# A change to a kernel

A Trainium2 kernel in raw Bass. Each change is traced through the code before it is run; then its result is given, and at the end why.

## The inputs

From the reference program:

~~~python
kernel_name = 'mk_gnn_preln_d4_gnn_r8_ad1e23'
~~~

The reference program's inputs, by name, type and shape:

~~~text
x: float32 [6250, 128]
src: int32 [106250]
dst: int32 [106250]
edge_attr_128: float32 [106250, 128]
edge_attr_16: float32 [106250, 16]
edge_attr_32: float32 [106250, 32]
edge_weight: float32 [106250]
L0_gnn_w_in: float32 [128, 64]
L0_gnn_b_in: float32 [64]
L0_gnn_w_f1: float32 [32, 64]
L0_gnn_b_f1: float32 [64]
L0_gnn_w_f2: float32 [64, 64]
L0_gnn_b_f2: float32 [64]
L0_gnn_w_o1: float32 [64, 128]
L0_gnn_b_o1: float32 [128]
L0_gnn_w_o2: float32 [128, 128]
L0_gnn_b_o2: float32 [128]
L1_gnn_W: float32 [128, 128]
L1_gnn_b: float32 [128]
L2_gnn_Wq: float32 [128, 128]
L2_gnn_Wk: float32 [128, 128]
L2_gnn_Wv: float32 [128, 128]
L2_gnn_Wek: float32 [128, 128]
L2_gnn_Wev: float32 [128, 128]
L2_gnn_W_exp: float32 [8, 8]
L2_gnn_W_out: float32 [128, 128]
L3_gnn_We1: float32 [16, 256]
L3_gnn_be1: float32 [256]
L3_gnn_We2: float32 [256, 128]
L3_gnn_be2: float32 [128]
L3_gnn_eps: float32 [1]
L3_gnn_Wm1: float32 [128, 256]
L3_gnn_bm1: float32 [256]
L3_gnn_g1: float32 [256]
L3_gnn_b1: float32 [256]
L3_gnn_m1: float32 [256]
L3_gnn_v1: float32 [256]
L3_gnn_Wm2: float32 [256, 128]
L3_gnn_bm2: float32 [128]
L3_gnn_g2: float32 [128]
L3_gnn_b2: float32 [128]
L3_gnn_m2: float32 [128]
L3_gnn_v2: float32 [128]
~~~

## The kernel

This version passes the check below. Parts that the changes do not touch are left out, as marked.

~~~python
from contextlib import ExitStack
import concourse.bass as bass
from concourse import mybir
F32 = mybir.dt.float32
I32 = mybir.dt.int32
I16 = mybir.dt.int16
BF16 = mybir.dt.bfloat16
ALU = mybir.AluOpType
ACT = mybir.ActivationFunctionType
AX_X = mybir.AxisListType.X
DVE = mybir.EngineType.DVE
PE = mybir.EngineType.PE
P = 128
N = 6250
E = 106250
D = 128
NB = -(-N // P)
NR = NB * P
NW = NR + P
G = 8
GE = G * P
T = -(-E // (2 * GE)) * 2 * G
NG = T // G
EP = T * P
R = 7
NI = NB // R
assert NI * R == NB and N < NR
T2 = -(-((EP + NB * (P - 1)) // P) // (2 * G)) * 2 * G
NG2 = T2 // G
# ... lines 30 to 33 left out
F0 = 64
XM = 2 * D
XS = XM + F0
XR = XS + 2
H = 8
# ... lines 39 to 44 left out
def load_values(nc, engine, ap, top):
    return nc.values_load_multi_w_load_instructions(
        ap, engines=(engine,), min_val=0, max_val=top, skip_runtime_bounds_check_because=IN_RANGE)[1]
class Space:
# ... lines 49 to 56 left out
    def sb(self, name, shape, dt=F32):
        return self.ctx.enter_context(self.nc.sbuf_tensor(f"{self.tag}_{name}", shape, dt))
    def ps(self, name, shape, dt=F32):
        return self.ctx.enter_context(self.nc.psum_tensor(f"{self.tag}_{name}", shape, dt))
# ... lines 61 to 151 left out
def histograms(nc, K, Dr, A, s):
    NC = -(-T // P)
# ... lines 154 to 157 left out
    blk_f, rel = s.sb("blk_f", [1, NC * P]), s.sb("rel", [P, T])
    w, rest = s.sb("w", [P, T, 2]), s.sb("rest", [P, T, 2])
    w3 = s.sb("w3", [P, T, 2, 3], BF16)
    parts = s.sb("parts", [P, T, 6])
# ... lines 162 to 171 left out
    firsts = s.sb("firsts", [1, NG2, 1])
    order, placed, wiped, loaded = s.sem("order"), s.sem("placed"), s.sem("wiped"), s.sem("loaded")
# ... lines 174 to 176 left out
    deg_kept, split, tick = s.sem("deg_kept"), s.sem("split"), s.sem("tick")
    blk_row, blk_ready, weights, tiles_ready, tiles_hot, tiles_read = (s.sem(n) for n in ("blk_row", "blk", "weights", "tiles", "tiles_hot", "tiles_read"))
    summed, chain, off_done, root, zeroed, by_tile_ready, turned_ps, turned_ready = (
        s.sem(n) for n in ("summed", "chain", "off", "root", "zeroed", "by_tile", "turned_ps", "turned"))
# ... lines 181 to 356 left out
def rows_of_ends(nc, K, Dr, s):
# ... lines 358 to 362 left out
    first_ready, low_ready, src_ready, t_ready, s_ready, o_ready, c_ready, kept, o_kept, stored = (
        s.sem(n) for n in ("first", "low", "src", "t", "s", "o", "c", "kept", "o_kept", "stored"))
# ... lines 365 to 442 left out
def nodes_before_filter(nc, K, Dr, s):
    hs, hT = s.sb("h", [P, 2, R, D]), s.sb("hT", [P, 2, R * D])
    h_in, none = s.sb("h_in", [P, 2, R, 3, F0], BF16), s.sb("none", [P, 3, F0], BF16)
# ... lines 446 to 452 left out
    h_ready, turned, copied, projected, y_ready, kept, tick, biases, filled, b_ready, b_split, moved, none_ready, own_ready = (
        s.sem(n) for n in ("h_ready", "turned", "copied", "projected", "y", "kept", "tick", "biases", "filled", "b", "b_split", "moved", "none", "own"))
    stored = [s.sem("stored0"), s.sem("stored1")]
    with nc.Block() as block:
# ... lines 457 to 488 left out
        def _(dve):
            def copy(i):
                dve.wait_ge(turned, i + 1)
                if i > 1:
                    dve.wait_ge(projected, i - 1)
                nc.vector.tensor_copy(hT[:, i % 2], p_t[i % 2][:, 0:R * D]).then_inc(copied, 1)
# ... lines 495 to 530 left out
def filter_edges(nc, K, Dr, A, s):
    L = 4
    C = G + 1
# ... lines 534 to 540 left out
    sp = s.sb("softplus", [P, GE // 2])
# ... lines 542 to 549 left out
    before, among = s.sb("before", [P, 2, G]), s.sb("among", [P, 2, G])
    ones16 = s.sb("ones16", [P, P], BF16)
    pos = s.sb("pos", [P, L, G], I32)
    rows = s.sb("rows", [P, 2, G, XR])
# ... lines 554 to 558 left out
    landed = [s.sem(f"landed{q}") for q in range(L)]
    near_landed = [s.sem(f"near{q}") for q in range(L)]
    scattered = [K.soft[0:2], K.soft[2:4]]
    K.soft_count = [NG // 2 * (G // 2) * 16] * 4
    (z_ready, sp_ready, w_ready, ws_ready, dhot_ready, hd_ready, hot_ready, loT_ready, new_ready, place_ready, first_ready,
     pos_ready, rows_ready, tick, chain, a_mag, a_exp, among_ready, picked_ready, before_ready, start16) = (
# ... lines 565 to 568 left out
    with nc.Block() as block:
        @block.sync
        def _(sp_):
            def load(g, q):
                first = load_values(nc, mybir.EngineType.SP, K.dst_i[0:1, bass.ds(g * G, G)], N)
                edges = bass.ds(g * GE, GE)
                for c in range(2):
                    nc.sync.dma_start(aT[32 * c:32 * c + 32, q, :], A["attr32T"][:, bass.ds(g * GE + c * (GE // 2), GE // 2)]).then_inc(landed[q], 16)
                nc.sync.dma_start(dst_b[:, q, :], Dr.dst16[:, edges].broadcast_to([P, GE])).then_inc(landed[q], 16)
                nc.sync.dma_start(src_b[:, q, :], Dr.src16[:, edges].broadcast_to([P, GE])).then_inc(landed[q], 16)
                nc.sync.dma_start(lo_b[:, q, :], Dr.lo16[:, edges].broadcast_to([P, GE])).then_inc(landed[q], 16)
                for j in range(G):
                    nc.sync.dma_start(near[:, q, j, :], Dr.h_in[bass.ds(first[j], P), :]).then_inc(near_landed[q], 16)
                nc.sync.dma_start(attr[:, q, :], A["attr128T"][:, edges]).then_inc(landed[q], 16)
# ... lines 583 to 599 left out
        def _(pe):
# ... lines 601 to 622 left out
            def targets(g, q, near_loads):
# ... lines 624 to 627 left out
                for j in range(G):
                    hot = dhot[:, q % 2, j * P:(j + 1) * P]
# ... lines 630 to 632 left out
            def group(g, q, near_loads, loads, last):
                h = q % 2
                pe.wait_ge(loT_ready, g + 1)
                pe.wait_ge(place_ready, g + 1)
                pe.wait_ge(picked_ready, g + 1)
                pe.sem_inc(tick, 1)
                for j in range(G):
                    to, of = p_first[:, j * NB:(j + 1) * NB], loT[:, h, j * P:(j + 1) * P]
                    nc.tensor.matmul(to, of, most[:, h, :, j], start=True, stop=False)
                    mm = nc.tensor.matmul(to, of, left[:, h, :, j], start=False, stop=True)
                mm.then_inc(first_ready, 1)
                if not last:
                    sources(g + 1, 1 - h)
                attributes(g, q, 0)
                targets(g, q, near_loads)
                attributes(g, q, 1)
                pe.wait_ge(sp_ready, g + 2)
                pe.wait_ge(ws_ready, g + 2)
                pe.sem_inc(tick, 1)
                nc.tensor.matmul(p_w[:].rearrange("p j c f -> p (j c f)"), ones16[0:F0, :], K.b_f2g[0:F0, :], start=True, stop=False, skip_group_check=True)
                for j in range(4):
                    mm = nc.tensor.matmul(p_w[:, j].rearrange("p c f -> p (c f)"), sp[:, j * P:(j + 1) * P], K.w_f2[:], start=False, stop=(j == 3), skip_group_check=True)
                mm.then_inc(w_ready, 2)
                if not last:
                    filter_first(g + 1, (q + 1) % L, loads)
# ... lines 658 to 665 left out
        def _(act):
# ... lines 667 to 678 left out
            def group(g, q, last, uses):
                h = q % 2
                for c in range(4):
                    if uses is not None and c % 2 == 0:
                        act.wait_ge(scattered[h][c // 2], uses * 16 * (G // 2))
                        act.sem_inc(tick, 1)
                    act.wait_ge(attr_ps, 4 * g + c + 1)
                    nc.scalar.copy(rows[:, h, 2 * c:2 * c + 2, 0:XM], p_attr[:, c % 2]).then_inc(attr_kept, 1)
                act.wait_ge(w_ready, 2 * g + 6)
                act.wait_ge(rows_ready, g + 1)
                act.sem_inc(tick, 1)
                for j in range(G):
                    ins = nc.scalar.activation(ws[:, h, j, :], p_w[:, j % 4, j // 4, :], ACT.Copy, scale=K.ew[:, bass.ds(g * G + j, 1)])
                ins.then_inc(ws_ready, 1)
                if not last:
                    softplus(g + 1, 1 - h)
# ... lines 695 to 704 left out
        def _(dve):
# ... lines 706 to 711 left out
            nc.vector.memset(carried[:, :, 1:C], 1.0).then_inc(start16, 1)
# ... lines 713 to 716 left out
            def source_hots(g, h):
# ... lines 718 to 720 left out
                nc.vector.tensor_tensor(out=oh_lo[:, h], in0=K.lane16[:].unsqueeze(1).broadcast_to([P, G, P]),
                                        in1=K.src_lo16[:, cols].unsqueeze(2).broadcast_to([P, G, P]), op=ALU.is_equal).then_inc(hot_ready, 1)
            def destination_hots(g, q, loads):
                dve.wait_ge(landed[q], loads * 96)
# ... lines 725 to 732 left out
            def places(g, h):
# ... lines 734 to 742 left out
                nc.vector.tensor_tensor(out=left[:, h], in0=place[:, h], in1=most[:, h], op=ALU.subtract).then_inc(place_ready, 1)
# ... lines 744 to 748 left out
            def pick(g, h, first):
                dve.wait_ge(first_ready, g + 3)
                if not first:
# ... lines 752 to 766 left out
            def products(g, q):
# ... lines 768 to 772 left out
                nc.vector.tensor_copy(rows[:, h, :, XS:XR], K.ends[:, bass.ds(g * G, G), :])
                nc.vector.tensor_mul(rows[:, h, :, XM:XS], p_hd[:], ws[:, h]).then_inc(rows_ready, 1)
            def group(g, q, loads, uses, first, last):
                h = q % 2
                places(g, h)
                if not last:
                    source_hots(g + 1, 1 - h)
                    destination_hots(g + 1, (q + 1) % L, loads)
                    turned_hots(g + 1, (q + 1) % L)
                if not first:
                    products(g - 1, (q - 1) % L)
                neighbours(g, q)
                softplus(g, h)
                pick(g, h, first)
                count(g, h)
                positions(g, q, uses)
# ... lines 789 to 791 left out
            for q in range(L):
                group(q, q, 1 + (q + 1) // L, None, q == 0, False)
            with nc.vector.Fori(1, NG // L - 1) as i:
                for q in range(L):
                    group(i * L + q, q, i + 1 + (q + 1) // L, 2 * i - 1 + q // 2, False, False)
            for q in range(L):
                group(NG - L + q, q, NG // L, NG // 2 - 3 + q // 2, False, q == L - 1)
            products(NG - 1, L - 1)
        @block.gpsimd
        def _(pool):
            for b in range(NB):
                nc.gpsimd.indirect_dma_start(Dr.by_src0, bass.IndirectOffsetOnAxis(K.pad_i[:, b:b + 1], 0), K.pad_row[:], None).then_inc(padded, 16)
            with nc.gpsimd.Fori(0, NG // L) as i:
                for q in range(L):
# ... lines 806 to 811 left out
                    for j in range(G):
                        nc.gpsimd.indirect_dma_start(Dr.by_src0, bass.IndirectOffsetOnAxis(pos[:, q, j:j + 1], 0), rows[:, q % 2, j, :], None).then_inc(scattered[q % 2][j // (G // 2)], 16)
# ... lines 814 to 817 left out
def sum_by_source(nc, K, Dr, s):
    L = 4
    rows = s.sb("rows", [P, L, G, XR - XM])
    hot = s.sb("hot", [P, L, G, P])
    none16 = s.sb("none16", [1, 512], BF16)
    p_sum = s.ps("p_sum", [F0, 2, G, P])
    landed = [s.sem(f"landed{q}") for q in range(L)]
    stored = [s.sem(f"stored{q}") for q in range(L)]
    hot_ready, summed, added, tick, noted, cleared, rel_ready = (s.sem(n) for n in ("hot", "summed", "added", "tick", "noted", "cleared", "rel"))
    with nc.Block() as block:
        @block.sync
        def _(sp):
            def load(g, q):
                nc.sync.dma_start(rows[:, q], Dr.by_src0[bass.ds(g * GE, GE), XM:XR].rearrange("(j p) f -> p j f", p=P)).then_inc(landed[q], 16)
            for q in range(L):
                load(q, q)
            def again(g, q):
                sp.wait_ge(summed, g - L + 1)
# ... lines 836 to 843 stand in the diff
                    again(i * L + q, q)
            for q in range(NG2 % L):
                again(NG2 // L * L + q, q)
        @block.gpsimd
        def _(pool):
# ... lines 849 to 854 stand in the diff
                for q in range(L):
                    note(i * L + q, q, i + 1)
            for q in range(NG2 % L):
                note(NG2 // L * L + q, q, NG2 // L + 1)
        @block.scalar
        def _(act):
            def keep(g, q):
                act.wait_ge(hot_ready, g + 1)
                act.sem_inc(tick, 1)
                nc.scalar.dma_start(Dr.hots[bass.ds(g * P, P), :], hot[:, q].rearrange("p j n -> p (j n)")).then_inc(stored[q], 16)
# ... lines 865 to 871 left out
        @block.vector
        def _(dve):
            for q in range(L):
                dve.sem_inc(stored[q], 16)
            nc.vector.memset(none16[:], 0.0).then_inc(cleared, 1)
            nc.vector.memset(K.acc[:], 0.0).then_inc(cleared, 1)
            nc.vector.memset(K.srt_f[:, T2:TP], -1.0)
# ... lines 879 to 887 stand in the diff
                nc.vector.tensor_tensor(out=hot[:, q], in0=K.lane[:].unsqueeze(1).broadcast_to([P, G, P]),
                                        in1=rel.unsqueeze(2).broadcast_to([P, G, P]), op=ALU.is_equal).then_inc(hot_ready, 1)
            def add(g, q):
                first = load_values(nc, DVE, K.srt_blk[0:1, bass.ds(g * G, 1)], NB)
                dve.wait_ge(summed, g + 1)
                dve.wait_ge(added, g + 2)
                window = K.acc[0:F0, bass.ds(first[0] * P, G * P)]
                nc.vector.tensor_tensor(out=window, in0=window, in1=p_sum[:, q % 2].rearrange("p j n -> p (j n)"), op=ALU.add).then_inc(added, 1)
            dve.sem_inc(added, 2)
# ... lines 897 to 900 left out
                for q in range(L):
                    add(i * L + q, q)
                    hots(i * L + q + 2, (q + 2) % L, i + 1 + (q + 2) // L)
            for g in range(full * L, NG2):
                add(g, g % L)
                if g + 2 < NG2:
                    hots(g + 2, (g + 2) % L, (g + 2) // L + 1)
# ... lines 908 to 915 stand in the diff
                for b in range(2):
                    nc.tensor.matmul(p_sum[:, h, 4 * b:4 * b + 4, :].rearrange("p j n -> p (j n)"), none16[0:1, 0:F0], none16[0:1, :], start=True, stop=False, skip_group_check=True)
                for j in range(G):
                    mm = nc.tensor.matmul(p_sum[:, h, bass.ds(slot[j], 1), :].rearrange("p a n -> p (a n)"), rows[:, q, j, 0:F0], hot[:, q, j, :],
                                          start=False, stop=False, skip_group_check=True)
# ... lines 921 to 929 stand in the diff
    last, gap, gap16 = s.sb("last", [P, NC + 1]), s.sb("gap", [P, NC, P]), s.sb("gap16", [P, NC, P], BF16)
    down, wrap, end16 = s.sb("down", [P, P]), s.sb("wrap", [P, P]), s.sb("end16", [1, 8], BF16)
    p_t = s.ps("p_t", [P, 2, -(-TP // 512), 512])
    p_first, p_prev = s.ps("p_first", [P, 1024]), s.ps("p_prev", [P, 512])
    t_ready, c_ready, f_ready, stored, made, prev_ready, gap_ready = (s.sem(n) for n in ("t", "c", "f", "stored", "made", "prev", "gap"))
    with nc.Block() as block:
        @block.tensor
        def _(pe):
            for k, numbers in enumerate((K.srt_f, K.srt_rel)):
                for c in range(NC):
                    nc.tensor.transpose(p_t[:, k, c // 4, c % 4 * P:(c % 4 + 1) * P], numbers[:, c * P:(c + 1) * P], K.ident[:]).then_inc(t_ready, 1)
# ... lines 941 to 948 left out
        def _(dve):
            nc.vector.memset(down[:, 0:1], 0.0).then_inc(made, 1)
            nc.vector.tensor_copy(down[:, 1:P], K.ident[:, 0:P - 1]).then_inc(made, 1)
            nc.vector.memset(wrap[:, 1:P], 0.0).then_inc(made, 1)
            nc.vector.tensor_copy(wrap[:, 0:1], K.ident[:, P - 1:P]).then_inc(made, 1)
            nc.vector.memset(last[:, 0:1], -1.0).then_inc(made, 1)
            nc.vector.memset(end16[:], -FAR).then_inc(gap_ready, 1)
            for k, to in enumerate((turned, turned16)):
                for c in range(0, NC, 4):
                    n = min(4, NC - c)
                    dve.wait_ge(t_ready, k * NC + c + n)
# ... lines 960 to 981 left out
def nodes_after_filter(nc, K, s):
    C = R * P
    mag, re, ln, both = (s.sb(n, [D, 2, C]) for n in ("mag", "relu", "ln", "both"))
    bias = s.sb("bias", [P, D])
    p_u = [s.ps(f"p_u{h}", [D, 2, 512]) for h in range(2)]
    p_o = [s.ps(f"p_o{h}", [P, 1024]) for h in range(2)]
    b_ready, bias_kept, u_ready, mag_ready, re_ready, e_ready, ln_ready, both_ready, o_ready, biased, added = (
        s.sem(n) for n in ("b", "bias_kept", "u", "mag", "relu", "e", "ln", "both", "o", "biased", "added"))
    with nc.Block() as block:
        @block.tensor
        def _(pe):
            def first(i):
# ... lines 994 to 996 left out
                for c in range(2):
                    mm = nc.tensor.matmul(p_u[i % 2][:, c, 0:C // 2], K.w_o1[:], K.acc[0:F0, i * C + c * (C // 2):i * C + (c + 1) * (C // 2)], start=True, stop=True)
                mm.then_inc(u_ready, 1)
            def second(i):
# ... lines 1001 to 1003 left out
                if i > 1:
                    pe.wait_ge(added, i - 1)
# ... lines 1006 to 1009 left out
            first(0)
            for i in range(NI):
                if i < NI - 1:
                    first(i + 1)
                second(i)
        @block.scalar
        def _(act):
            nc.scalar.preload_act_table_set("natural_log_exp_and_others")
            for i in range(NI):
# ... lines 1019 to 1022 left out
                nc.scalar.activation(mag[:, h].rearrange("p (c n) -> p c n", c=2), p_u[h][:, :, 0:C // 2], ACT.Abs, bias=K.b_o1[:]).then_inc(mag_ready, 1)
                nc.scalar.activation(re[:, h].rearrange("p (c n) -> p c n", c=2), p_u[h][:, :, 0:C // 2], ACT.Relu, bias=K.b_o1[:]).then_inc(re_ready, 1)
# ... lines 1025 to 1029 left out
        def _(dve):
# ... lines 1031 to 1041 left out
            nc.vector.tensor_tensor(out=x(0), in0=x(0), in1=bias[:].unsqueeze(1).broadcast_to([P, R, D]), op=ALU.add).then_inc(biased, 1)
            soft(0)
            for i in range(NI):
                if i < NI - 1:
                    nc.vector.tensor_tensor(out=x(i + 1), in0=x(i + 1), in1=bias[:].unsqueeze(1).broadcast_to([P, R, D]), op=ALU.add).then_inc(biased, 1)
                    soft(i + 1)
                if i:
                    dve.wait_ge(added, i)
# ... lines 1050 to 1052 left out
                nc.vector.tensor_tensor(out=x(i), in0=x(i), in1=p_o[i % 2][:, 0:R * D].rearrange("p (r d) -> p r d", d=D), op=ALU.add).then_inc(added, 1)
            dve.wait_ge(added, NI)
# ... lines 1055 to 1058 left out
    h_ready, x_ready, dh_ready, turned, kept, stored, tick = (s.sem(n) for n in ("h", "x", "dh", "t", "kept", "stored", "tick"))
# ... lines 1060 to 1096 left out
def sum_by_target(nc, K, Dr, s):
    L = 4
    idx = s.sb("idx", [P, L, G], I32)
    rows = s.sb("rows", [P, L, G, D])
    hot = s.sb("hot", [P, 2, G, P])
    p_sum = s.ps("p_sum", [D, 2, 4, P])
    fetched = K.soft
    prior = [K.soft_count[q] for q in range(L)]
    K.soft_count = [n + NG // L * G * 16 for n in prior]
    hot_ready, summed, added, tick, idx_ready = (s.sem(n) for n in ("hot", "summed", "added", "tick", "idx"))
    with nc.Block() as block:
# ... lines 1108 to 1123 left out
        def _(act):
# ... lines 1125 to 1129 left out
            def group(g, q, again, ahead):
                if ahead:
                    numbers(g + 3, (q + 3) % L, again)
# ... lines 1133 to 1142 left out
        def _(dve):
# ... lines 1144 to 1149 left out
            def group(g, q, last):
                at = load_values(nc, DVE, K.dst_i[0:1, bass.ds(g * G, G)], N)
                if not last:
                    dve.wait_ge(summed, 2 * g + 4)
                    dve.sem_inc(tick, 1)
                for j in range(G):
                    if not last:
                        one_hot(g + 1, (q + 1) % 2, j)
                    if j % 4 == 0:
                        dve.wait_ge(summed, 2 * g + j // 4 + 5)
                    dve.wait_ge(added, (g + 1) * G + j)
                    window = K.acc[:, bass.ds(at[j], P)]
                    nc.vector.tensor_tensor(out=window, in0=window, in1=p_sum[:, j // 4, j % 4, :], op=ALU.add).then_inc(added, 1)
# ... lines 1163 to 1182 left out
def nodes_after_gcn(nc, K, s):
    C = R * P
    sums, t, z = s.sb("sums", [D, 2, C]), s.sb("t", [P, R, D]), s.sb("z", [P, R, D])
    p_o = [s.ps(f"p_o{h}", [P, 1024]) for h in range(2)]
    s_ready, o_ready, t_ready, z_ready, added = (s.sem(n) for n in ("s", "o", "t", "z", "added"))
# ... lines 1188 to 1221 left out
def nodes_before_attention(nc, K, Dr, s):
# ... lines 1223 to 1225 left out
    h_ready, turned, copied, made, q_kept, kv_kept, tick = (s.sem(n) for n in ("h", "t", "copied", "made", "q", "kv", "tick"))
    stored = [s.sem("stored0"), s.sem("stored1")]
    parts = [(0, 4), (4, 3)]
    with nc.Block() as block:
# ... lines 1230 to 1269 left out
        def _(dve):
            def copy(i):
                dve.wait_ge(turned, i + 1)
                if i > 1:
                    dve.wait_ge(made, 2 * i - 2)
                nc.vector.tensor_copy(hT[:, i % 2].rearrange("p r d -> p (r d)"), p_t[:, 0:R * D]).then_inc(copied, 1)
# ... lines 1276 to 1292 left out
def attention_edges(nc, K, Dr, s):
    L = 4
    C = G // 2
# ... lines 1296 to 1303 left out
    landed = [s.sem(f"landed{q}") for q in range(L)]
# ... lines 1305 to 1308 left out
    K.soft_count = [n + u * 16 * G for n, u in zip(prior, uses)]
    v_stored = [s.sem(f"v_stored{q}") for q in range(L)]
    l_stored = [s.sem("l_stored0"), s.sem("l_stored1")]
    idx_ready, shot_ready, q_ready, kv_ready, prod_ready, score_ready, turned, scoreT_ready, mixed, logit_ready, tick = (
        s.sem(n) for n in ("idx", "shot", "q", "kv", "prod", "score", "turned", "scoreT", "mixed", "logit", "tick"))
    with nc.Block() as block:
        @block.sync
        def _(sp):
            def load(g, q):
                nc.sync.dma_start(ekv[:, q], Dr.by_src0[bass.ds(g * GE, GE), 0:XM].rearrange("(j p) f -> p j f", p=P)).then_inc(landed[q], 16)
                nc.sync.dma_start(src_b[:, q, :], Dr.rel16[:, bass.ds(g * GE, GE)].broadcast_to([P, GE])).then_inc(landed[q], 16)
            def group(g, q, last):
                sp.wait_ge(kv_ready, 2 * g + 2)
                sp.sem_inc(tick, 1)
                nc.sync.dma_start(Dr.v2[bass.ds(g * GE, GE), :].rearrange("(j p) f -> p j f", p=P), kv[:, q, :, D:2 * D]).then_inc(v_stored[q], 16)
                if not last:
                    sp.wait_ge(shot_ready, g + 1)
                    sp.sem_inc(tick, 1)
                    load(g + L, q)
# ... lines 1328 to 1356 left out
        def _(act):
# ... lines 1358 to 1376 left out
            def group(g, q, stores, again, ahead):
                h = q % 2
                if ahead:
                    numbers(g + 3, (q + 3) % L, again)
                if stores is not None:
                    scores(g - 1, 1 - h)
                    logits(g - 1, 1 - h, stores)
# ... lines 1384 to 1397 left out
        def _(dve):
# ... lines 1399 to 1404 left out
            def group(g, q, i, last):
                h = q % 2
                if not last:
                    one_hots(g + 1, (q + 1) % L, i + 1 + (q + 1) // L)
                dve.wait_ge(fetched[q], (i + 1) * 16 * G + prior[q])
                dve.sem_inc(tick, 1)
                for c in range(2):
                    both = kv[:, q, C * c:C * c + C, :]
                    nc.vector.tensor_tensor(out=both, in0=both, in1=ekv[:, q, C * c:C * c + C, :], op=ALU.add).then_inc(kv_ready, 1)
                for c in range(2):
                    dve.wait_ge(kv_ready, 2 * g + c + 1)
                    dve.wait_ge(q_ready, 2 * g + c + 3)
                    dve.sem_inc(tick, 1)
                    nc.vector.tensor_tensor(out=prod[:, h, C * c:C * c + C, :], in0=p_q[:, h, c], in1=kv[:, q, C * c:C * c + C, 0:D], op=ALU.mult).then_inc(prod_ready, 1)
                dve.wait_ge(prod_ready, 2 * g + 6)
                dve.wait_ge(turned, g + 1)
                nc.vector.tensor_reduce(out=score[:, h, :], in_=prod[:, h].rearrange("p j (h d) -> p (j h) d", d=HD), axis=AX_X, op=ALU.add).then_inc(score_ready, 1)
# ... lines 1422 to 1428 left out
        def _(pe):
# ... lines 1430 to 1442 left out
            def scores(g, h):
# ... lines 1444 to 1447 left out
                nc.tensor.transpose(p_l[:, 0, :], score[:, h, :], K.ident[:]).then_inc(turned, 1)
# ... lines 1449 to 1464 left out
def softmax_weights(nc, K, Dr, s):
    CH = P // H
# ... lines 1467 to 1471 left out
    parts = [(x, y - x) for x, y in zip(ends, ends[1:])]
# ... lines 1473 to 1476 left out
    p_row, p_col = s.ps("p_row", [1, 4, P]), s.ps("p_col", [P, 512])
    gap_landed, half_landed = s.sem("gap_landed"), [s.sem("half0"), s.sem("half1")]
    masks, forward, backward, edges_ready, rows_ready, row_kept, runs, cols_ready, carried, best_ready, shifted, e_ready, stored, turned_ready = (
        s.sem(n) for n in ("masks", "forward", "backward", "edges", "rows", "row_kept", "runs", "cols", "carried", "best", "shifted", "e", "stored", "turned"))
    HEAD, TAIL, TOP, BOTTOM = range(4)
    back = slice(None, None, -1)
    def of_head(tile, h, first, n):
        return tile[h::H, first:first + n].rearrange("c (t e) -> c t e", e=P)
    def in_tiles(rows, h, first, n):
        return rows.rearrange("(c t h) e -> h c t e", h=H, c=CH)[h][:, first // P:(first + n) // P, :]
    with nc.Block() as block:
        @block.sync
        def _(sp):
            for h in range(H):
                nc.sync.dma_start(gap[h::H, 0:M], Dr.gap16[:, 0:EP2].rearrange("a (c m) -> (a c) m", c=CH)).then_inc(gap_landed, 16)
                nc.sync.dma_start(gap[h::H, M:M + 8],
                                  Dr.gap16[:, M:M + EP2].rearrange("a (c m) -> (a c) m", c=CH)[:, 0:8]).then_inc(gap_landed, 16)
            for k, (first, n) in enumerate(halves):
                for h in range(H // 2, H):
                    nc.sync.dma_start(of_head(a, h, first, n), in_tiles(Dr.logit, h, first, n)).then_inc(half_landed[k], 16)
            for k, (first, n) in enumerate(parts):
                sp.wait_ge(e_ready, k + 1)
                for h in range(H):
                    nc.sync.dma_start(in_tiles(Dr.expo, h, first, n), of_head(a, h, first, n)).then_inc(stored, 16)
            sp.wait_ge(stored, 16 * H * PARTS)
        @block.scalar
        def _(act):
            for k, (first, n) in enumerate(halves):
                for h in range(H // 2):
                    nc.scalar.dma_start(of_head(a, h, first, n), in_tiles(Dr.logit, h, first, n)).then_inc(half_landed[k], 16)
            for k, (first, n) in enumerate(parts):
                act.wait_ge(shifted, k + 1)
                part = a[:, first:first + n]
                nc.scalar.activation(part, part, ACT.Exp).then_inc(e_ready, 1)
        @block.vector
        def _(dve):
            nc.vector.memset(run[:], 0.0).then_inc(runs, 1)
            dve.wait_ge(gap_landed, 32 * H)
# ... lines 1515 to 1519 left out
            dve.wait_ge(half_landed[0], 16 * H)
            nc.vector.tensor_tensor_scan(out=best[:, 0:HALF], data0=gap[:, 0:HALF], data1=a[:, 0:HALF], initial=-FAR, op0=ALU.add, op1=ALU.max).then_inc(forward, 1)
            dve.wait_ge(half_landed[1], 16 * H)
# ... lines 1523 to 1530 left out
            nc.vector.tensor_copy(row[:].rearrange("a k (h c) -> a k c h", c=CH), p_row[:].rearrange("a k (c h) -> a k c h", h=H)).then_inc(row_kept, 1)
# ... lines 1532 to 1535 left out
            for n, first in enumerate((0, 2)):
                nc.vector.tensor_copy(turned[:, n, :].rearrange("a (c h) -> a c h", h=H), run[:, n, first:first + P].rearrange("a (h c) -> a c h", c=CH)).then_inc(turned_ready, 1)
# ... lines 1538 to 1540 left out
            for k, (first, n) in enumerate(parts):
                part = slice(first, first + n)
                for m, mask in enumerate((head, tail)):
# ... lines 1544 to 1546 left out
        @block.tensor
        def _(pe):
            pe.wait_ge(edges_ready, 4)
            for k in range(4):
                nc.tensor.transpose(p_row[0:1, k, :], edge[:, k:k + 1], K.ident[:]).then_inc(rows_ready, 1)
            pe.wait_ge(turned_ready, 2)
            for n in range(2):
                nc.tensor.transpose(p_col[:, n:n + 1], turned[0:1, n, :], K.ident[0:1, 0:1]).then_inc(cols_ready, 1)
# ... lines 1555 to 1567 stand in the diff
        s.sem(n) for n in ("t", "ex", "wv", "summed", "added", "tick", "cleared", "slots", "wiped"))
    with nc.Block() as block:
        @block.sync
        def _(sp):
            def load(g, q):
# ... lines 1573 to 1586 stand in the diff
            for q in range(NG2 % L):
                again(NG2 // L * L + q, q)
        @block.gpsimd
        def _(pool):
            def weigh(g, q, loads):
                h = q % 2
                pool.wait_ge(landed[q], loads * 32)
                pool.wait_ge(ex_ready, g + 1)
                pool.sem_inc(tick, 1)
                nc.gpsimd.tensor_tensor(out=wv[:, h, :, 0:D].rearrange("p j (h d) -> p j h d", d=HD), in0=vv[:, q].rearrange("p j (h d) -> p j h d", d=HD),
                                        in1=wv[:, h, :, D:W].unsqueeze(3).broadcast_to([P, G, H, HD]), op=ALU.mult).then_inc(wv_ready, 1)
            with nc.gpsimd.Fori(0, NG2 // L) as i:
                for q in range(L):
                    weigh(i * L + q, q, i + 1)
            for q in range(NG2 % L):
                weigh(NG2 // L * L + q, q, NG2 // L + 1)
        @block.scalar
# ... lines 1604 to 1622 stand in the diff
                    group(i * 2 + h, h, False)
            group(NG2 - 2, 0, False)
            group(NG2 - 1, 1, True)
        @block.vector
        def _(dve):
            dve.sem_inc(added, 2)
            nc.vector.memset(none[:], 0.0).then_inc(cleared, 1)
# ... lines 1630 to 1657 stand in the diff
                pe.wait_ge(wv_ready, g + 1)
# ... lines 1659 to 1669 stand in the diff
            pe.wait_ge(slots_ready, 2)
            full = (NG2 - 1) // L
            with nc.tensor.Fori(0, full) as i:
                for q in range(L):
                    turn(i * L + q + 1, (q + 1) % L, i + 1 + (q + 1) // L)
                    products(i * L + q, q, i + 1)
            for g in range(full * L, NG2):
                if g + 1 < NG2:
                    turn(g + 1, (g + 1) % L, (g + 1) // L + 1)
                products(g, g % L, g // L + 1)
def nodes_after_attention(nc, K, Dr, s):
    C = R * P
    v, mean, diff, diffT = s.sb("v", [P, 2, R, D]), s.sb("mean", [P, R, D]), s.sb("diff", [P, R, D]), s.sb("diffT", [P, C])
    guard, rden = s.sb("guard", [P, NB, H]), s.sb("rden", [P, NB, H])
    p_t, p_o = s.ps("p_t", [P, 1024]), s.ps("p_o", [P, 1024])
    g_ready, r_ready, m_ready, diff_ready, turned, diffT_ready, o_ready, added, tick = (
        s.sem(n) for n in ("g", "r", "m", "diff", "turned", "diffT", "o", "added", "tick"))
    landed = [s.sem("landed0"), s.sem("landed1")]
    with nc.Block() as block:
        @block.sync
        def _(sp):
            table = Dr.kv.rearrange("(b p) f -> p b f", p=P)
            for i in range(NI):
                if i > 1:
                    sp.wait_ge(diff_ready, i - 1)
                nc.sync.dma_start(v[:, i % 2], table[:, i * R:(i + 1) * R, D:2 * D]).then_inc(landed[i % 2], 16)
        @block.vector
        def _(dve):
            nc.vector.tensor_scalar(guard[:], K.sums[:, 0:NB, D:D + H], 1e-30, None, ALU.max).then_inc(g_ready, 1)
# ... lines 1699 to 1701 left out
            def differences(i):
                blocks = slice(i * R, (i + 1) * R)
# ... lines 1704 to 1706 left out
                nc.vector.tensor_tensor(out=mean[:].rearrange(heads, h=H), in0=K.sums[:, blocks, 0:D].rearrange(heads, h=H),
                                        in1=rden[:, blocks, :].unsqueeze(3).broadcast_to([P, R, H, HD]), op=ALU.mult).then_inc(m_ready, 1)
                dve.wait_ge(m_ready, i + 1)
                dve.wait_ge(landed[i % 2], 16 * (i // 2 + 1))
# ... lines 1711 to 1714 left out
            for i in range(NI):
                if i < NI - 1:
                    differences(i + 1)
                if i:
                    dve.wait_ge(added, i)
# ... lines 1720 to 1722 left out
                nc.vector.tensor_tensor(out=x, in0=x, in1=p_o[:, 0:C].rearrange("p (r d) -> p r d", d=D), op=ALU.add).then_inc(added, 1)
            dve.wait_ge(added, NI)
            step_stats(nc, K, NI - 1)
        @block.tensor
        def _(pe):
            for i in range(NI):
# ... lines 1729 to 1731 left out
                for r in range(R):
                    tr = nc.tensor.transpose(p_t[:, r * P:(r + 1) * P], diff[:, r, :], K.ident[:])
                tr.then_inc(turned, 1)
                pe.wait_ge(diffT_ready, i + 1)
                if i:
                    pe.wait_ge(added, i)
# ... lines 1738 to 1741 left out
        def _(act):
            for i in range(NI):
# ... lines 1744 to 1746 left out
                nc.scalar.copy(diffT[:], p_t[:, 0:C]).then_inc(diffT_ready, 1)
def nodes_before_gine(nc, K, Dr, s):
# ... lines 1749 to 1751 left out
    p_t, p_w, p_c = s.ps("p_t", [P, 1024]), s.ps("p_w", [P, 512]), s.ps("p_c", [P, 4, P])
    h_ready, tab_ready, turned, kept, stored, tick, w_ready, c_ready, blank, placed = (
        s.sem(n) for n in ("h", "tab", "t", "kept", "stored", "tick", "w", "c", "blank", "placed"))
    with nc.Block() as block:
# ... lines 1756 to 1762 left out
        def _(pe):
            pe.sem_inc(turned, 1)
            for m in range(2):
                tr = nc.tensor.transpose(p_w[:, m * 16:(m + 1) * 16], K.we1[:, m * P:(m + 1) * P], K.ident[0:16, 0:16])
# ... lines 1767 to 1782 left out
        def _(dve):
# ... lines 1784 to 1796 left out
            with nc.vector.Fori(0, NI) as i:
                dve.wait_ge(h_ready, i + 1)
                dve.wait_ge(stored, i * 16 + 16)
                nc.vector.tensor_tensor(out=tab[:], in0=hs[:], in1=bias[:].unsqueeze(1).broadcast_to([P, R, D]), op=ALU.add).then_inc(tab_ready, 1)
# ... lines 1801 to 1815 left out
def sum_messages(nc, K, Dr, A, s):
    L = 4
    idx = s.sb("idx", [P, L, G], I32)
    rows = s.sb("rows", [P, L, G, D])
    msg = s.sb("msg", [P, 2, G, D])
    hot = s.sb("hot", [P, 2, G, P])
    aT = s.sb("attrT", [P, L, P])
    p_sum = [s.ps(f"p_sum{h}", [D, 2, 4, P]) for h in range(2)]
    p_msg = [s.ps(f"p_msg{h}", [P, 2, 4, D]) for h in range(2)]
    landed = [s.sem(f"landed{q}") for q in range(L)]
    fetched = K.soft
    prior = [K.soft_count[q] for q in range(L)]
    K.soft_count = [n + NG // L * G * 16 for n in prior]
    hot_ready, summed, added, tick, m_ready, pre_ready, msg_ready, idx_ready = (
        s.sem(n) for n in ("hot", "summed", "added", "tick", "m", "pre", "msg", "idx"))
    with nc.Block() as block:
        @block.sync
        def _(sp):
            def load(g, q):
                nc.sync.dma_start(aT[:, q, :], A["attr16T"][:, bass.ds(g * GE, GE)].rearrange("k (j e) -> j k e", e=P)).then_inc(landed[q], 16)
# ... lines 1836 to 1858 left out
        def _(act):
            def numbers(g, q):
                nc.scalar.copy(idx[:, q, :], K.src_i[:, bass.ds(g * G, G)]).then_inc(idx_ready, 1)
            def group(g, q, fetches, ahead):
                if ahead:
                    act.wait_ge(fetched[q], fetches * 16 * G + prior[q])
                    act.sem_inc(tick, 1)
                    numbers(g + L, q)
                for c in range(2):
                    act.wait_ge(pre_ready, 2 * g + c + 5)
                    act.sem_inc(tick, 1)
                    part = msg[:, q % 2, 4 * c:4 * c + 4, :]
                    nc.scalar.activation(part, part, ACT.Relu).then_inc(msg_ready, 1)
# ... lines 1872 to 1916 left out
        def _(pe):
# ... lines 1918 to 1924 left out
            def sums(g, h):
                pe.wait_ge(hot_ready, g + 1)
                pe.wait_ge(added, g * G + G)
                pe.sem_inc(tick, 1)
                for c in range(2):
                    pe.wait_ge(msg_ready, 2 * g + c + 1)
                    pe.sem_inc(tick, 1)
                    for j in range(4 * c, 4 * c + 4):
                        mm = nc.tensor.matmul(p_sum[h][:, c, j % 4, :], msg[:, h, j, :], hot[:, h, j, :], start=True, stop=True)
                    mm.then_inc(summed, 1)
# ... lines 1935 to 1945 left out
def nodes_after_gine(nc, K, out, s):
    parts = [(b, min(4, NB - b)) for b in range(0, NB, 4)]
# ... lines 1948 to 1954 left out
    chain, root, folded, u_ready, r_ready, o_ready, t_ready, y_ready, z_ready = (
# ... lines 1956 to 2034 left out
def build(nc, A, out):
    K, Dr = Names(), Names()
# ... lines 2037 to 2039 left out
    Dr.h_in = nc.dram_tensor("h_in", (NW, 3 * F0), BF16, kind=SCRATCH).ap()
# ... lines 2041 to 2050 left out
        K.soft, K.padded = [k.sem(f"soft{q}") for q in range(4)], k.sem("padded")
        K.x = k.sb("x", [P, NB, D])
        K.ew = k.sb("ew", [P, T])
        K.dst_f, K.dst_i = k.sb("dst_f", [P, T]), k.sb("dst_i", [P, T], I32)
        K.src_i = k.sb("src_i", [P, T], I32)
        K.dst_blk = k.sb("dst_blk", [1, T], I32)
        K.srt_blk, K.srt_slot = k.sb("srt_blk", [1, T2], I32), k.sb("srt_slot", [1, T2], I32)
        K.base, K.mix = k.sb("base", [P, T2]), k.sb("mix", [G * H, G * H])
        K.lane, K.node_col = k.sb("lane", [P, P]), k.sb("node_col", [P, NB + 1])
        K.ident, K.ones = k.sb("ident", [P, P]), k.sb("ones", [P, P])
        K.dinv, K.stats = k.sb("dinv", [P, NB]), k.sb("stats", [P, NB, 6])
        K.rstd, K.sd, K.shift = k.sb("rstd", [P, NB]), k.sb("sd", [P, NB]), k.sb("shift", [P, NB])
        K.w_in, K.b_in = k.sb("w_in", [D, F0]), k.sb("b_in", [1, F0])
        K.w_f1, K.b_f1 = k.sb("w_f1", [64, 2 * F0]), k.sb("b_f1", [2 * F0, 1])
        K.w_f2, K.b_f2, K.b_f2g = k.sb("w_f2", [2 * F0, 2 * F0]), k.sb("b_f2", [1, F0]), k.sb("b_f2g", [F0, G * F0], BF16)
        K.w_o1, K.b_o1, K.w_o2, K.b_o2 = k.sb("w_o1", [F0, D]), k.sb("b_o1", [D, 1]), k.sb("w_o2", [D, D]), k.sb("b_o2", [1, D])
        K.w1, K.b1 = k.sb("w1", [D, D]), k.sb("b1", [P, D])
        K.wqkv, K.wekv = k.sb("wqkv", [D, 3 * D]), k.sb("wekv", [D, 2 * D])
        K.w_out = k.sb("w_out", [D, D])
        K.we1, K.be1, K.we2, K.be2 = k.sb("we1", [16, 2 * D]), k.sb("be1", [P, 2]), k.sb("we2", [P, 2, D]), k.sb("be2", [1, D])
        K.eps, K.wm1, K.wm2 = k.sb("eps", [P, 1]), k.sb("wm1", [D, 2 * D]), k.sb("wm2", [P, 2, D])
        K.bn1, K.bn2 = k.sb("bn1", [P, 2, 5]), k.sb("bn2", [P, 5, D])
# ... lines 2073 to 2122 left out
                K.sums = d.sb("sums", [P, NB + G // 2, D + H])
# ... lines 2124 to 2160 left out
~~~

## The check

Each version is built for the chip and then run in the instruction-level simulator with its race detector on. The run must end, and the outputs must be finite and agree with the reference within bounds. A version can fail by a data race, a semaphore race, a deadlock, NaN or inf, wrong values, a read of memory that it has not written, or a refusal by the build. The simulator fills memory that was never written with NaN and refuses most reads of bytes that still belong to an earlier tile.

## Change 1, to the kernel above

~~~diff
--- before.py
+++ after.py
@@ -836,8 +836,6 @@
                 nc.sync.sem_inc(tick, 1)
                 sp.wait_ge(noted, g - L + 1)
                 nc.sync.sem_inc(tick, 1)
-                sp.wait_ge(rel_ready, g - L + 1)
-                nc.sync.sem_inc(tick, 1)
                 load(g, q)
             with nc.sync.Fori(1, NG2 // L) as i:
                 for q in range(L):
@@ -849,6 +847,7 @@
             def note(g, q, loads):
                 pool.wait_ge(landed[q], loads * 16)
                 pool.sem_inc(tick, 1)
+                nc.gpsimd.tensor_tensor(out=K.srt_rel[:, bass.ds(g * G, G)], in0=rows[:, q, :, F0], in1=K.base[:, bass.ds(g * G, G)], op=ALU.subtract).then_inc(rel_ready, 1)
                 nc.gpsimd.tensor_copy(K.srt_f[:, bass.ds(g * G, G)], rows[:, q, :, F0])
                 nc.gpsimd.tensor_copy(K.srt_dst[:, bass.ds(g * G, G)], rows[:, q, :, F0 + 1]).then_inc(noted, 1)
             with nc.gpsimd.Fori(0, NG2 // L) as i:
@@ -879,9 +878,7 @@
             nc.vector.memset(K.srt_rel[:, T2:TP], -1.0)
             dve.wait_ge(cleared, 2)
             def hots(g, q, loads):
-                dve.wait_ge(landed[q], loads * 16)
                 rel = K.srt_rel[:, bass.ds(g * G, G)]
-                nc.vector.tensor_sub(rel, rows[:, q, :, F0], K.base[:, bass.ds(g * G, G)]).then_inc(rel_ready, 1)
                 dve.wait_ge(rel_ready, g + 1)
                 dve.wait_ge(stored[q], loads * 16)
                 dve.sem_inc(tick, 1)
@@ -908,8 +905,10 @@
         @block.tensor
         def _(pe):
             pe.wait_ge(cleared, 1)
-            def sums(g, q):
+            def sums(g, q, loads):
                 h = q % 2
+                pe.wait_ge(landed[q], loads * 16)
+                pe.sem_inc(tick, 1)
                 slot = load_values(nc, PE, K.srt_slot[0:1, bass.ds(g * G, G)], G - 1)
                 pe.wait_ge(hot_ready, g + 1)
                 pe.wait_ge(added, g + 1)
@@ -921,9 +920,9 @@
                 mm.then_inc(summed, 1)
             with nc.tensor.Fori(0, NG2 // L) as i:
                 for q in range(L):
-                    sums(i * L + q, q)
+                    sums(i * L + q, q, i + 1)
             for q in range(NG2 % L):
-                sums(NG2 // L * L + q, q)
+                sums(NG2 // L * L + q, q, NG2 // L + 1)
 def sorted_row(nc, K, Dr, s):
     NC, LAST = TP // P, T2 - TP + P
     turned, turned16 = s.sb("turned", [P, NC, P]), s.sb("turned16", [P, NC, P], BF16)
@@ -1555,13 +1554,16 @@
 def weighted_sums(nc, K, Dr, s):
     L = 4
     W = D + H
-    C = G // 2
+    C = 2
+    Q = G // C
     vv, expT = s.sb("vv", [P, L, G, D]), s.sb("expT", [G * H, L, P])
     wv = s.sb("wv", [P, 2, G, W])
     hot = s.sb("hot", [P, L, G, P])
     none = s.sb("none", [P, C, W])
-    firsts, slot_row = s.sb("firsts", [1, 2 * NG2, 1], I32), s.sb("slot_row", [1, T2], I32)
-    p_ex, p_sum = s.ps("p_ex", [P, 2, 512]), s.ps("p_sum", [P, 2, C, 256])
+    firsts, slot_row = s.sb("firsts", [1, Q * NG2, 1], I32), s.sb("slot_row", [1, T2], I32)
+    p_all = s.ps("p_all", [P, 2, Q, 512])
+    p_sum = p_all[:, :, :, 0:C * W].rearrange("p h c (s f) -> p h c s f", f=W)
+    p_ex = p_all[:, :, 0, 512 - G * H:512]
     landed = [s.sem(f"landed{q}") for q in range(L)]
     hot_landed = [s.sem(f"hot{q}") for q in range(L)]
     t_ready, ex_ready, wv_ready, summed, added, tick, cleared, slots_ready, wiped = (
@@ -1573,14 +1575,14 @@
                 nc.sync.dma_start(vv[:, q], Dr.v2[bass.ds(g * GE, GE), :].rearrange("(j p) f -> p j f", p=P)).then_inc(landed[q], 16)
                 nc.sync.dma_start(expT[:, q, :], Dr.expo[bass.ds(g * G * H, G * H), :]).then_inc(landed[q], 16)
                 nc.sync.dma_start(hot[:, q].rearrange("p j n -> p (j n)"), Dr.hots[bass.ds(g * P, P), :]).then_inc(hot_landed[q], 16)
-            for q in range(L):
-                load(q, q)
             def again(g, q):
                 sp.wait_ge(wv_ready, g - L + 1)
                 sp.sem_inc(tick, 1)
-                sp.wait_ge(summed, 2 * (g - L) + 6)
+                sp.wait_ge(summed, Q * (g - L) + 3 * Q)
                 sp.sem_inc(tick, 1)
                 load(g, q)
+            for q in range(L):
+                load(q, q)
             with nc.sync.Fori(1, NG2 // L) as i:
                 for q in range(L):
                     again(i * L + q, q)
@@ -1604,19 +1606,20 @@
         def _(act):
             def weights(g, h):
                 act.wait_ge(t_ready, g + 1)
-                act.wait_ge(summed, 2 * g + 2)
-                nc.scalar.copy(wv[:, h, :, D:W], p_ex[:, h, 0:G * H].rearrange("p (j h) -> p j h", h=H)).then_inc(ex_ready, 1)
-            def wipe(c):
-                nc.scalar.copy(p_sum[:, c, :, 0:W], none[:]).then_inc(wiped, 1)
+                act.wait_ge(summed, Q * g + Q)
+                nc.scalar.copy(wv[:, h, :, D:W], p_ex[:, h].rearrange("p (j h) -> p j h", h=H)).then_inc(ex_ready, 1)
+            def wipe(h, c):
+                nc.scalar.copy(p_sum[:, h, c], none[:]).then_inc(wiped, 1)
             def group(g, h, last):
                 if not last:
                     weights(g + 1, 1 - h)
-                    for c in range(2):
-                        act.wait_ge(added, 2 * g + c + 3)
-                        wipe(c)
+                    for c in range(Q):
+                        act.wait_ge(added, Q * g + c + 3)
+                        wipe(h, c)
             act.wait_ge(cleared, 1)
-            for c in range(2):
-                wipe(c)
+            for h in range(2):
+                for c in range(Q):
+                    wipe(h, c)
             weights(0, 0)
             with nc.scalar.Fori(0, NG2 // 2 - 1) as i:
                 for h in range(2):
@@ -1630,28 +1633,28 @@
             nc.vector.tensor_copy(firsts[:], K.srt_blk[:].rearrange("a (g j) -> a g j", j=C)[:, :, 0:1]).then_inc(slots_ready, 1)
             dve.wait_ge(slots_ready, 1)
             nc.vector.tensor_tensor(out=slot_row[:].rearrange("a (g j) -> a g j", j=C), in0=K.srt_blk[:].rearrange("a (g j) -> a g j", j=C),
-                                    in1=firsts[:].broadcast_to([1, 2 * NG2, C]), op=ALU.subtract).then_inc(slots_ready, 1)
-            def group(g):
-                first = load_values(nc, DVE, firsts[0:1, bass.ds(2 * g, 2), 0], NB)
-                for c in range(2):
-                    dve.wait_ge(summed, 2 * g + c + 5)
+                                    in1=firsts[:].broadcast_to([1, Q * NG2, C]), op=ALU.subtract).then_inc(slots_ready, 1)
+            def group(g, h):
+                first = load_values(nc, DVE, firsts[0:1, bass.ds(Q * g, Q), 0], NB)
+                for c in range(Q):
+                    dve.wait_ge(summed, Q * g + c + 2 * Q + 1)
                     dve.sem_inc(tick, 1)
-                    dve.wait_ge(added, 2 * g + c + 2)
+                    dve.wait_ge(added, Q * g + c + 2)
                     dve.sem_inc(tick, 1)
                     blocks = K.sums[:, bass.ds(first[c], C), :]
-                    nc.vector.tensor_tensor(out=blocks, in0=blocks, in1=p_sum[:, c, :, 0:W], op=ALU.add).then_inc(added, 1)
+                    nc.vector.tensor_tensor(out=blocks, in0=blocks, in1=p_sum[:, h, c], op=ALU.add).then_inc(added, 1)
             nc.vector.memset(K.sums[:], 0.0).then_inc(cleared, 1)
             dve.wait_ge(cleared, 2)
             with nc.vector.Fori(0, NG2 // 2) as i:
                 for h in range(2):
-                    group(i * 2 + h)
+                    group(i * 2 + h, h)
         @block.tensor
         def _(pe):
-            pe.sem_inc(summed, 4)
+            pe.sem_inc(summed, 2 * Q)
             def turn(g, q, loads):
                 pe.wait_ge(landed[q], loads * 32)
                 pe.sem_inc(tick, 1)
-                nc.tensor.transpose(p_ex[:, q % 2, 0:G * H], expT[:, q, :], K.ident[0:G * H, 0:G * H]).then_inc(t_ready, 1)
+                nc.tensor.transpose(p_ex[:, q % 2], expT[:, q, :], K.ident[0:G * H, 0:G * H]).then_inc(t_ready, 1)
             def products(g, q, loads):
                 h = q % 2
                 slot = load_values(nc, PE, slot_row[0:1, bass.ds(g * G, G)], C - 1)
@@ -1659,11 +1662,11 @@
                 pe.sem_inc(tick, 1)
                 pe.wait_ge(hot_landed[q], loads * 16)
                 pe.sem_inc(tick, 1)
-                for c in range(2):
-                    pe.wait_ge(wiped, 2 * g + c + 1)
+                for c in range(Q):
+                    pe.wait_ge(wiped, Q * g + c + 1)
                     pe.sem_inc(tick, 1)
                     for j in range(c * C, (c + 1) * C):
-                        mm = nc.tensor.matmul(p_sum[:, c, bass.ds(slot[j], 1), 0:W].rearrange("p a f -> p (a f)"), hot[:, q, j, :], wv[:, h, j, :],
+                        mm = nc.tensor.matmul(p_sum[:, h, c, bass.ds(slot[j], 1), :].rearrange("p a f -> p (a f)"), hot[:, q, j, :], wv[:, h, j, :],
                                               start=False, stop=False, skip_group_check=True)
                     mm.then_inc(summed, 1)
             turn(0, 0, 1)
~~~

### Trace

1. Hunks in order.
- `again` in `sum_by_source` loses `sp.wait_ge(rel_ready, g - L + 1)`.
- `note` on GpSimd gains a subtract into `K.srt_rel` that increments `rel_ready`.
- `hots` on VectorE loses its `landed[q]` wait and its own subtract.
- `sums` on PE gains `loads` and a `landed[q]` wait; both callers pass it.
- `weighted_sums` takes `C = 2`, `Q = 4`. `firsts` becomes `[1, Q * NG2, 1]`. One PSUM tensor `p_all` `[P, 2, Q, 512]` holds both `p_sum` and `p_ex`.
- SP: `load` calls move below `again`; its `summed` count becomes `4(g-4)+12`.
- ACT: `weights` and `wipe` get new counts and an `h` index.
- DVE: `group(g, h)` makes four adds per group. PE: initial `summed` is 8, with four waits on `wiped` per group.

2. The moved subtract. Its inputs are `rows[:, q, :, F0]` and `K.base`, its output `K.srt_rel`; all are used as SBUF tiles, so GpSimd meets no PSUM. It follows `pool.wait_ge(landed[q], loads * 16)`, so `rows` is filled. DVE still holds `dve.wait_ge(rel_ready, g + 1)` before reading `rel`. For g=0 that needs 1, for g=5 it needs 6, and only GpSimd increments it now. The DVE memset covers `T2:TP`, which is disjoint.

3. The removed SP wait. Could load g+4 overwrite `rows[:, q]` under the subtract? `noted` is attached to the last of three Pool instructions on the same rows. The Trainium skill's GPSIMD engine reference says that each core takes instruction N+1 after its share of N and that completion needs all eight cores. A `noted` increment therefore implies that the subtract's shares are done. DVE no longer reads `rows`. The line `sp.wait_ge(noted, g - L + 1)` covers the reuse.

4. PE and `rows`. `pe.wait_ge(landed[q], loads * 16)` asks 16 on the first trip, 32 on the second, and `NG2 // L + 1` loads in the tail. The next load into q waits on `summed`, after this wait, so the count cannot run ahead. The cycle load, note, hots, sums, load has no back edge within one group. This half holds.

5. Shapes in `weighted_sums`. T2 = 8·NG2, so pairs number 4·NG2 = Q·NG2, matching `firsts`. `W = 136`, so `C * W = 272` floats; `p_ex` takes columns 448 to 511 of the 512. They do not overlap. `p_all` is 2·4·2048 = 16384 bytes, all eight banks. `sum_messages` likewise fills 4·4096 bytes, so eight banks per phase fit. `none` is `[P, 2, 136]`, matching `p_sum[:, h, c]`. A slot of 0 or 1 keeps each output inside one bank. The lines that fill `K.srt_blk` are left out; a pair spanning more than two blocks cannot be judged here.

6. Counts, by hand.
- `summed` starts at 8. Add (0,0) waits for 9, add (0,3) for 12, add (1,0) for 13.
- `added` starts at 2. Add (0,0) waits for 2, wipe of (0,0) for 3.
- `wiped`: eight initial wipes. Products 0 need 1 to 4, products 1 need 5 to 8, products 2 need 9 to 12, which are the wipes after group 0's adds.
- `weights(g)` waits for 4g+4, group g-2's products; for g=0 and 1 the initial 8 serve.
- `again(4)` waits for 12, group 0's end.
- Last: `group(NG2 - 1, 1, True)` makes no wipe, and products NG2-1 use those of group NG2-3.

No deadlock appears: `turn(g + 1)` precedes products g, so `weights(g + 1)` can finish.

7. Written bits. `turn` writes into bank (h,0), where `p_sum[:, h, 0]` accumulates with `start=False`. Could clearing the bank's bits lose a partial sum? The PE order is turn(1), products 0, turn(2), products 1. turn(2) writes bank (0,0) after both matmuls of products 0 there, and before products 2. No clear falls between j=0 and j=1. A clear bit gives an overwrite of zero-wiped data, and a set bit adds to zero. The values come out right.

8. Who orders the engines in bank (h,0)? Before the change `p_ex` had its own two banks; now the transpose, the ACT copy, the DVE add and the ACT wipe share one. The Trainium skill's PSUM page says that two engines on one bank and quadrant at once collide, disjoint columns included.
- Start: ACT runs `wipe(0, 0)` after `act.wait_ge(cleared, 1)`. PE runs `turn(0, 0, 1)` after `pe.wait_ge(landed[q], loads * 32)`. `cleared` comes from DVE and `landed` from DMA, so nothing links the two writes. `turn(1)` against `wipe(1, 0)` is the same: `wiped` is only waited on inside `products`, after `turn(1)` has been issued.
- Steady state: DVE adds (0,0) from bank (0,0) once `summed` is 9. PE goes on through c=1..3 and then `turn(2)` writes bank (0,0), waiting only on `landed[2]`, preloaded. No wait on `added` stands there. `wipe(0, 0)` for group 0 is unordered with it too.
- Middle, g=6: `again(6)` waits for `summed` 20, the end of group 2's products. Add (4,0) reads bank (0,0) and is ordered with `turn(6)` by nothing.

9. Does another line close it indirectly? Before `turn(2)` PE has passed `wv_ready` 1, `hot_landed[0]` and `wiped` 4. None follows add (0,0). `weights(2)` reads bank (0,0) after `t_ready` 3 and `summed` 12; neither carries `added` 3 from DVE. ACT's `wipe(0, 0)` in group 0 follows `weights(1)` and does wait for `added` 3, which orders `weights(2)` behind add (0,0). So the ACT copy closes, while PE's transpose stays open.

10. Weighing. The first half and all counts hold, and the values would be right without collisions. The open pair is PE's transpose against ACT's wipe, then against DVE's add, in one PSUM bank at disjoint columns. It is met first at `turn(0, 0, 1)` against the initial wipe. The forecast is a race reported as a PSUM bank conflict; the remaining doubt is whether disjoint columns of one bank are reported when the accesses do not meet in time.

Verdict before the run: it fails with a data race (chance of passing: 20 in 100).

### Result

The version failed with a data race.

~~~text
PsumBankConflict: PSUM bank conflict (core 0): PE WRITE(sum2_p_all) and the earlier Activation WRITE(sum2_p_all) both use PSUM bank 0, partitions 0-31, and nothing orders them: the earlier instruction is Activation instruction #3164 and engine PE is only synchronized with Activation instructions through #3163.
Prior Instruction I-10910 : ACT TensorCopy wait:S[sum2_cleared]>=1 out=[dt.float32@sum2_p_all_set:[[4096, 128], [1, 272]]] in=[dt.float32@sum2_none_set:[[272, 128], [1, 272]]]  update:S[sum2_wiped]++1
Current Instruction I-11168 :  PE Matmult out=[dt.float32@sum2_p_all_set+448:[[4096, 128], [1, 64]]] in=[dt.float32@k_ident_set:[[128, 64], [1, 64]], dt.float32@sum2_expT_set:[[512, 64], [1, 128]]] start_tensor_calc=True stop_tensor_calc=True is_transpose=True tile_size=(64, 128) tile_position=(0, 0)  update:S[sum2_t]++1
~~~

## Trying a fix

Step 8 found this fault: instruction I-11168 is `turn(0, 0, 1)` at column 448 of bank 0, I-10910 the initial `wipe(0, 0)`. `turn` must wait for the last wipe of its bank, `wiped` at `Q * g + 1`; that wipe already follows the DVE add.

~~~diff
--- before.py
+++ after.py
@@ -1655,4 +1655,6 @@
                 pe.wait_ge(landed[q], loads * 32)
                 pe.sem_inc(tick, 1)
+                pe.wait_ge(wiped, Q * g + 1)
+                pe.sem_inc(tick, 1)
                 nc.tensor.transpose(p_ex[:, q % 2], expT[:, q, :], K.ident[0:G * H, 0:G * H]).then_inc(t_ready, 1)
             def products(g, q, loads):
~~~

Turns 0, 1 and 2 wait for counts 1, 5 and 9: the two initial wipes of column zero, then the one after add (0,0). That wipe needs `weights(1)` and products 0, both issued before `turn(2)`, so no cycle forms. Cleared bits afterwards make products overwrite zeros. The remaining risk is a hidden fault, likely in left-out lines such as those that fill `K.srt_blk`; a pass is expected. Chance of passing: 87 in 100.

The patched version passed the check.

The pass confirms the order and counts in the simulator; the patched version was not run on a chip. The patch cures the fault. "That wipe already follows the DVE add" fails for the initial wipes, which follow no add. Given up is some overlap: `turn(g + 1)` precedes products g, which therefore now wait for add (g-1,0) and its wipe. The forecast's doubt about `K.srt_blk` rested on left-out lines.

## Why change 1 failed

The rule is on the Trainium skill's PSUM page: two engines may not use one bank and 32-partition quadrant at once, even at disjoint columns. Before the change `p_ex` had two banks to itself, so the wipes and adds of `p_sum` never met the transpose. A chip would be exposed: the page reports `PSUM_COLLISION` and mostly dropped ACT writes when the accesses overlap. Whether they overlap here was not run.

The trace in hindsight. The forecast was right, and step 8 decided it by naming the pair that the message reported. The result settles step 10's doubt: disjoint columns of one bank, 0 to 271 and 448 to 511, are reported on missing order alone. Step 8's further pair, `turn(2)` against add (0,0), was not the one reported; in the patched version it is ordered too, because `turn(2)` waits for the wipe that follows that add. The `sum_by_source` half, which steps 2 to 4 cleared, stays unchanged in the patched version. Step 5 left the block span of a pair open, on left-out lines.

To carry over. When a PSUM tile is moved into spare columns of another tile's bank, list every engine that touches that bank and find a wait, or a chain of waits, that orders each cross-engine pair of accesses in one 32-partition quadrant of it, including the first wipe against the first transpose.
